# A change to a kernel

A Trainium2 kernel in raw Bass. Each change is traced through the code before it is run; then its result is given, and at the end why.

## The inputs

The reference program's inputs, by name, type and shape:

~~~text
x: float32 [6250, 128]
src: int32 [100000]
dst: int32 [100000]
edge_type_32: int32 [100000]
node_type_16: int32 [6250]
L0_gnn_Wk: float32 [2, 16, 128, 128]
L0_gnn_Wq: float32 [2, 16, 128, 128]
L0_gnn_Wv: float32 [2, 16, 128, 128]
L0_gnn_Wa: float32 [2, 16, 128, 128]
L0_gnn_Watt: float32 [2, 8, 32, 16, 16]
L0_gnn_Wmsg: float32 [2, 8, 32, 16, 16]
L0_gnn_pri: float32 [2, 8, 32]
L0_gnn_skip: float32 [2, 16]
L0_gnn_ln_g: float32 [2, 128]
L0_gnn_ln_b: float32 [2, 128]
L0_gnn_ff_w: float32 [128, 128]
L0_gnn_ff_b: float32 [128]
~~~

## The kernel

This version passes the check below. Parts that the changes do not touch are left out, as marked.

~~~python
import numpy as np
import concourse.bass as bass
from concourse import mybir
from contextlib import ExitStack
P = 128
N, E, D, H, HS, RT, NT, L = 6250, 100000, 128, 8, 16, 32, 16, 2
NTILES = -(-N // P)
NPAD = NTILES * P
SORTED_TILES = NTILES - 1 + NT
GROUP = 4
GROUPS = SORTED_TILES // GROUP
ETILES = -(-E // P)
ROWS_EACH = 7
ECOLS = ROWS_EACH * P
EPARTS = -(-(ETILES + 1) // ROWS_EACH)
EROWS = EPARTS * ROWS_EACH
BLOCK = 32
QUAD = 4
EDGE_QUADS = -(-ETILES // QUAD)
NBLOCKS = -(-(EDGE_QUADS + NTILES - 1) * QUAD // BLOCK)
SLOTS = NBLOCKS * BLOCK
SCOLS = -(-SLOTS // P)
CHUNKS = P // H
PER_CHUNK = BLOCK // CHUNKS
CLEN = PER_CHUNK * P
QPB = BLOCK // QUAD
NQUADS = NBLOCKS * QPB
FIRST_WEIGHED = 4
FIRST_SUMMED = FIRST_WEIGHED + 1
# ... lines 30 to 36 stand in the diff
STEP_WORDS = 4
READY, TILE, READ, WEIGH = range(STEP_WORDS)
ATTEND_STEPS = NBLOCKS * QPB + ADD_LATER
Q_BANK = (1, 2, 4)
Q_AHEAD = len(Q_BANK) - 1
CHAIN_BANK = 3
REL_SCALE, REL_CAST, REL_LEFT, REL_STORE = 6, (8, 11, 14), (10, 13), 5
BIG = 1.0e30
NO_NODE = 8192.0
NO_DST = 20000.0
EPS = 1e-5
X_PART = [0, 0, 0, 1, 1, 1, 2, 2]
W_PART = [0, 1, 2, 0, 1, 2, 0, 1]
PARTS = len(X_PART)
Z_BANK, OUT_BANK = (1, 7), (3, 4)
IN_BANK, QKV_BANK, SPREAD_BANK, TABLE_BANK, TABLE_BANKS = 0, 1, (2, 3), 4, 4
KV_RING = 4
ACT_HEADS = [0, 2, 4, 6, 8, 10, 12, 14, 15]
DVE_HEADS = [k for k in range(2 * H) if k not in ACT_HEADS]
# ... lines 56 to 62 stand in the diff
RHS0 = D - H
SUMC = H + D
NODE_PARTS = (slice(0, 21), slice(21, NTILES - 7), slice(NTILES - 7, NTILES))
PREP_GATES = (0, 2)
FIRST_LATE = NTILES - 7
ZERO_BLOCKS = range(2, 19)
RING = 8
FULL, SPAN = NTILES - 1, 8
NEVER_EMPTY = 5 * SORTED_TILES // SPAN
def gnn_kernel(nc, x, src, dst, etype, ntype, Wk, Wq, Wv, Wa, Watt, Wmsg, pri, skip, ln_g, ln_b, ff_w, ff_b, out):
    F32, I32, BF16 = mybir.dt.float32, mybir.dt.int32, mybir.dt.bfloat16
    ALU, ACT, AX = mybir.AluOpType, mybir.ActivationFunctionType, mybir.AxisListType
    PE_, DVE_ = mybir.EngineType.PE, mybir.EngineType.DVE
    ctx = ExitStack()
    with ctx:
        def sb(name, shape, dt):
            return ctx.enter_context(nc.sbuf_tensor(name, shape, dt))
        def sem(name):
            return ctx.enter_context(nc.semaphore(name))
        def dram(name, shape, dt):
            return nc.dram_tensor(name, shape, dt).ap()
        def bc(ap, axis, n):
            u = ap.unsqueeze(axis)
            shape = list(u.shape)
            shape[axis] = n
            return u.to_broadcast(shape)
        table = dram("relation_table", [N * RT, TABLE_ROW], F32)
        q_dram = dram("q_rows", [NPAD, D], F32)
        agg_dram = dram("aggregated_rows", [SORTED_TILES * P, SUMC], F32)
        agg_nodes = dram("sums_by_node", [NPAD, SUMC], F32)
# ... lines 93 to 97 left out
        w_parts = dram("relation_weight_parts", [L, 2, 3, H, HS, RT * HS], BF16)
# ... lines 99 to 106 left out
        crossing = sb("crossing", [1, SCOLS * P // BLOCK], F32)
        steps = sb("steps", [1, ATTEND_STEPS * STEP_WORDS], I32)
        quad_weighed = sb("quad_weighed", [1, EDGE_QUADS], I32)
# ... lines 110 to 122 left out
        sums = sb("sums", [P, NTILES, SUMC], F32)
# ... lines 124 to 131 left out
        row_words_ = ROW_RING * QUAD * TABLE_ROW
        rows = region[:, 0:row_words_].rearrange("p (r s n) -> p r s n", r=ROW_RING, s=QUAD)
        weighed_rows = region[:, row_words_:row_words_ + WEIGHED_RING * QUAD * SUMC].rearrange("p (r s n) -> p r s n", r=WEIGHED_RING, s=QUAD)
# ... lines 135 to 137 left out
        onehotT = wqf[:, NTILES * D:NTILES * D + len(Q_BANK) * QUAD * P].rearrange("p (r s e) -> p r s e", r=len(Q_BANK), s=QUAD)
# ... lines 139 to 141 left out
        kv_left = spare[:, 6144:6144 + 4 * D].rearrange("p (r k d) -> p r k d", r=2, d=HS)
# ... lines 143 to 145 left out
        rel_p = [[whole[:, at:at + 512].bitcast(BF16) for whole, at in places]
# ... lines 147 to 163 left out
        g_in, o = take(wqf, NT * 4 * D, 2 * GROUP * SUMC, **pairs)
        ring = lambda n, words: dict(pattern="p (r a b) -> p r a b", r=n, a=GROUP, b=words)
        o_in, o = take(region, 0, RING * GROUP * SUMC, **ring(RING, SUMC))
# ... lines 167 to 183 left out
        onehots, o = take(arena, 0, ONEHOT_RING * QUAD * P, "p (r s e) -> p r s e", r=ONEHOT_RING, s=QUAD)
        score, o = take(arena, o, 2 * BLOCK * H, "p (r s h) -> p r s h", r=2, h=H)
        masked, o = take(arena, o, BLOCK * H, "p (i j h) -> p i j h", i=PER_CHUNK, h=H)
# ... lines 187 to 191 left out
        below_max, o = take(arena, o, BLOCK * H, "p (s h) -> p s h", h=H)
        places_words = arena[:, o:o + DST_RING * QUAD * P // 2]
        edge_places = places_words.bitcast(BF16).rearrange("p (r e) -> p r e", r=DST_RING)
        flags, o = take(arena, o + DST_RING * QUAD * P // 2, 4 * CLEN, "p (r k e) -> p r k e", r=2, k=2)
# ... lines 196 to 205 left out
        bank = [ctx.enter_context(nc.psum_tensor(f"bank{i}", [P, 512], F32)) for i in range(8)]
# ... lines 207 to 234 left out
        hn_ready, res_scaled = sem("hn_ready"), sem("res_scaled")
        hnT_psum, hnT_ready, out_psum, out_ready = sem("hnT_psum"), sem("hnT_ready"), sem("out_psum"), sem("out_ready")
        qkv_psum, upper_ready, kvq_ready, spread_ready = sem("qkv_psum"), sem("upper_ready"), sem("kvq_ready"), sem("spread_ready")
        spread_T = [sem(f"spread_T{i}") for i in range(2)]
        spreadT_ready = [sem(f"spreadT_ready{i}") for i in range(2)]
        q_scattered = [sem(f"q_scattered{i}") for i in range(KV_RING)]
        q_in = [sem(f"q_in{i}") for i in range(4)]
        table_psum, stage_act, stage_dve = sem("table_psum"), sem("stage_act"), sem("stage_dve")
        table_stored = [sem(f"table_stored{i}") for i in range(STAGES)]
        rows_in = [sem(f"rows_in{r}") for r in range(ROW_RING)]
        rows_ready = sem("rows_ready")
        onehot_ready, onehotT_ready = sem("onehot_ready"), sem("onehotT_ready")
        places_stored = sem("places_stored")
        places_in = [sem(f"places_in{i}") for i in range(DST_RING)]
        q_psum, prod_ready, score_ready = sem("q_psum"), sem("prod_ready"), sem("score_ready")
        flags_in = [sem(f"flags_in{i}") for i in range(2)]
        masked_ready, masked_T, scans_ready = sem("masked_ready"), sem("masked_T"), sem("scans_ready")
        chunk_rows, carry_ready, carry_T, max_ready, max_T = (sem("chunk_rows"), sem("carry_ready"), sem("carry_T"),
# ... lines 253 to 259 stand in the diff
        act_chain = sem("act_chain")
        passed = sem("passed")
        sums_early, node_sums_stored, agg_stored = sem("sums_early"), sem("node_sums_stored"), sem("agg_stored")
        pa = region_a
        src_i = pa[:, 0:ECOLS].bitcast(I32)
        typ_i = pa[:, 896:896 + ECOLS].bitcast(I32)
        dst_i = pa[:, 1792:1792 + ECOLS + 4].bitcast(I32)
        dst_f = pa[:, 3600:3600 + ECOLS + 4]
        changes = pa[:, 4500:4500 + 2 * ECOLS].rearrange("p (k e) -> p k e", k=2)
        srow = pa[:, 6300:6300 + SCOLS * 3 * P].rearrange("p (c k e) -> p c k e", c=SCOLS, k=3)
        later = wqf[:, NT * 3 * D:]
        key_f = later[:, 0:ECOLS]
        s_loc = later[:, ECOLS:ECOLS + SCOLS * P].rearrange("p (c e) -> p c e", c=SCOLS)
        s_valid = later[:, 1920:1920 + SCOLS * P].rearrange("p (c e) -> p c e", c=SCOLS)
        slot_dt = later[:, 2944:2944 + SCOLS]
        cross_col = later[:, 2952:2952 + SCOLS]
        slot_ready = later[:, 2960:2960 + SCOLS]
        slot_ring = later[:, 2968:2968 + SCOLS]
        quad_last = later[:, 2976:2978]
# ... lines 279 to 347 left out
        block = ctx.enter_context(nc.Block())
        def shifted(i, par, n):
            return i + (par + n) // 2, (par + n) % 2
        def is_pair(i):
            return not isinstance(i, int) or 0 <= i < GROUPS // 2
        class Block:
            def __init__(self, turn, at):
                self.turn, self.at, self.b = turn, at, TURN * turn + at
                self.par, self.half = at % 2, (TURN // 2) * turn + at // 2
                self.known = isinstance(turn, int)
                self.real = not self.known or 0 <= self.b < NBLOCKS
            def shift(self, n):
                return Block(self.turn, self.at + n)
            def quad(self, l, q):
                return self.b * QPB + (l * NQUADS + q)
        def ahead(block_, q, n):
            return (block_, q + n) if q + n < QPB else (block_.shift(1), q + n - QPB)
        def place_of(block_, q, ring):
            return (block_.at * QPB + q) % ring
        def q_place(block_, q):
            return place_of(block_, q, len(Q_BANK))
        def ring_uses(r):
            return len(range(r, EDGE_QUADS, ROW_RING))
        def late_quad(block_, q, first):
            return (block_.shift(-1), q - first) if q >= first else (block_.shift(-2), q - first + QPB)
        def wait(eng, semaphore, value):
            if not (isinstance(value, int) and value <= 0):
                eng.wait_ge(semaphore, value)
        class Chain:
            def __init__(self, eng, semaphore):
                self.eng, self.semaphore, self.n = eng, semaphore, 0
            def step(self, instruction):
                instruction.then_inc(self.semaphore, 1)
                self.n = self.n + 1
                return self.n
            def wait(self, upto=None):
                self.eng.wait_ge(self.semaphore, self.n if upto is None else upto)
        def repeat(eng, count, body, chain=None):
            start = chain.n if chain else 0
            body(0)
            per = (chain.n - start) if chain else 0
            if count > 1:
# ... lines 390 to 421 left out
        def _(sp):
# ... lines 423 to 455 left out
            for h in range(H):
                sp.dma_start(rel_pri[h * HS:(h + 1) * HS, 0, :], pri[0, h:h + 1, :].to_broadcast([HS, RT])).then_inc(rel_in, 16)
# ... lines 458 to 465 left out
            def load_relations(l):
                for k, w in enumerate((Watt, Wmsg)):
                    for h in range(H):
                        sp.dma_start(rel_f[l][h * HS:(h + 1) * HS, k * RT * HS:(k + 1) * RT * HS].rearrange("d (t o) -> d t o", o=HS),
                                     w[l, h].rearrange("t d o -> d t o")).then_inc(rel_in, 16)
                for h in range(H):
                    sp.dma_start(rel_pri[h * HS:(h + 1) * HS, l, :], pri[l, h:h + 1, :].to_broadcast([HS, RT])).then_inc(rel_in, 16)
            def store_parts(l):
                for w in range(3):
                    sp.wait_ge(rel_cast, 3 * l + w + 1)
                    for k in range(2):
                        sp.dma_start(w_parts[l, k, w].rearrange("h d n -> (h d) n"),
                                     rel_p[l][w][:, k * RT * HS:(k + 1) * RT * HS]).then_inc(parts_stored[w], 16)
            def relation_weights(l):
                for w in range(3):
                    sp.wait_ge(parts_stored[w], 32 * (l + 1))
                    for k, s in ((k, s) for s in range(PARTS) if W_PART[s] == w for k in range(2)):
                        sp.dma_start(w_rel[s * HS:(s + 1) * HS, k * H:(k + 1) * H, :],
# ... lines 484 to 486 left out
            def store_node_sums(part):
                sp.dma_start(agg_nodes.rearrange("(c p) d -> p c d", p=P)[:, part], sums[:, part]).then_inc(node_sums_stored, 16)
# ... lines 489 to 527 left out
            def attend(l):
                def load_flags(b):
                    for k in range(2):
                        rows_ = flag_rows[k, bass.ds(b * BLOCK, BLOCK), :]
                        source = bc(rows_.rearrange("(j i) e -> j (i e)", i=PER_CHUNK), 1, H)
                        sp.dma_start(flags[:, b % 2, k, :], source).then_inc(flags_in[b % 2], 16)
                def load_places(b, q):
                    quad = b * QPB + (l * NQUADS + q)
                    wait(sp, onehotT_ready, quad - (DST_RING - 1))
                    source = place_rows[bass.ds(b * BLOCK + q * QUAD, QUAD), :].rearrange("s e -> (s e)")
                    sp.dma_start(edge_places[:, q % DST_RING], bc(source, 0, P)).then_inc(places_in[q % DST_RING], 16)
                def load_block(b):
                    wait(sp, scans_ready, b + (l * NBLOCKS - 1))
# ... lines 541 to 548 left out
                for k, part in enumerate(Q_PARTS):
                    sp.dma_start(q_rows[:, part], q_dram.rearrange("(c p) d -> p c d", p=P)[:, part]).then_inc(q_in[k], 16)
                for par in range(2):
                    sp.wait_ge(stored[par], 16 * HALF_GROUPS * (l + 1))
                def zero_part(k):
                    sp.wait_ge(pool_const, 4)
                    count = SUMC // len(ZERO_BLOCKS)
                    whole = agg_dram.rearrange("(p r) d -> p (r d)", p=P).rearrange("p (k n) -> p k n", n=SORTED_TILES)
                    sp.dma_start(whole[:, k * count:(k + 1) * count], bc(zero_words, 1, count)).then_inc(agg_zeroed, 16)
                for b in range(NBLOCKS):
# ... lines 559 to 562 left out
                sp.wait_ge(rows_ready, EDGE_QUADS * (l + 1))
                load_weights(l + 1)
                if l == 0:
# ... lines 566 to 568 left out
                    sp.wait_ge(sum_added, NQUADS)
# ... lines 570 to 577 left out
        def _(pool):
# ... lines 579 to 592 left out
            def fused(l):
# ... lines 594 to 612 left out
                def split_kv(tile):
# ... lines 614 to 616 left out
                    kv = kvq[:, k, D:3 * D].rearrange("p (k d) -> p k d", d=HS)
# ... lines 618 to 621 left out
                    chain.step(nc.gpsimd.tensor_copy(spread[:, :, 3:6, :], bc(left, 2, 3)))
                    chain.wait()
                    nc.gpsimd.tensor_tensor(spread[:, :, 6:8, :], bc(left, 2, 2), bc(spread[:, :, 3, :], 2, 2),
# ... lines 625 to 664 left out
                    for t in range(GROUP):
                        n = g * GROUP + t
                        pool.indirect_dma_start(out=out, out_offset=bass.IndirectOffsetOnAxis(ap=scatter_node[:, n:n + 1], axis=0),
                                                in_=o_out[:, g % 2, t], in_offset=None, bounds_check=N - 1, oob_is_err=False
                                                ).then_inc(scattered[g % 2], 16)
                for i in range(-2, GROUPS + 2):
                    if 0 <= i - 2 < GROUPS:
                        scatter(i - 2)
                    if i < GROUPS:
                        power(i)
            def attend(l):
                for r in range(STAGES):
                    pool.wait_ge(table_stored[r], 16 * stage_uses(r) * (l + 1))
                def gather(quad):
                    r = quad % ROW_RING
                    if quad >= ROW_RING:
                        read = pool.value_load(quad_weighed[0:1, quad - ROW_RING:quad - ROW_RING + 1], min_val=1, max_val=NQUADS)
                        pool.wait_ge(weighted, read + l * NQUADS)
# ... lines 683 to 688 stand in the diff
                def hand_on(quad):
                    r = quad % ROW_RING
                    pool.wait_ge(rows_in[r], 64 * (quad // ROW_RING + 1 + l * ring_uses(r)))
                    pool.sem_inc(rows_ready, 1)
                def store_sums(c):
                    pool.indirect_dma_start(out=agg_dram, out_offset=bass.IndirectOffsetOnAxis(ap=place_row[:, c:c + 1], axis=0),
                                            in_=sums[:, c], in_offset=None,
# ... lines 696 to 703 stand in the diff
                if l == 0:
                    pool.sem_inc(sums_early, 1)
                    return
                pool.sem_inc(passed, 1)
                pool.wait_ge(agg_zeroed, 16 * len(ZERO_BLOCKS))
                for c in range(FIRST_LATE):
                    store_sums(c)
                pool.wait_ge(sum_added, NQUADS * (l + 1))
                for c in range(FIRST_LATE, NTILES):
                    store_sums(c)
            for l in range(L):
                fused(l)
                attend(l)
            finish()
        @block.scalar
        def _(act):
            chain = Chain(act, act_chain)
            act.wait_ge(type_in, 32)
            for k, w in enumerate((Watt, Wmsg)):
                for h in range(H):
                    act.dma_start(rel_f[0][h * HS:(h + 1) * HS, k * RT * HS:(k + 1) * RT * HS].rearrange("d (t o) -> d t o", o=HS),
# ... lines 725 to 727 left out
            def cast_of(l, n):
# ... lines 729 to 732 left out
                nc.scalar.copy(rel_p[l][n], rel_f[l]).then_inc(rel_cast, 1)
# ... lines 734 to 736 left out
            def layer_constants(l):
                act.wait_ge(layer_const_in, (64, 64 * 2 + 32)[l])
                nc.scalar.activation(alpha_t[:, :], alpha_t[:, :], ACT.Exp, scale=-1.0).then_inc(alpha_exp, 1)
# ... lines 740 to 746 left out
            def fused(l):
                if l:
                    layer_constants(0)
                def evict(tile, heads):
                    r, stored_ = stage_free(l, tile)
                    wait(act, table_stored[r], stored_)
                    for k in heads:
                        act.wait_ge(table_psum, 2 * H * (l * TILES + tile.n) + k + 1)
                        nc.scalar.copy(stage[:, r, :, k * HS:(k + 1) * HS],
                                       bank[TABLE_BANK + k % TABLE_BANKS][:, :].rearrange("p (t o) -> p t o", t=RT)).then_inc(stage_act, 1)
                def turn_hn(tile):
                    act.wait_ge(hnT_psum, l * GROUPS + tile.g + 1)
                    wait(act, qkv_psum, l * TILES + tile.n)
                    nc.scalar.copy(g_hnT, by_tile(bank[SPREAD_BANK[1]])).then_inc(hnT_ready, 1)
                def keep_qkv(tile):
# ... lines 762 to 764 left out
                    heads = bank[QKV_BANK][:, D:3 * D].rearrange("p (k d) -> p k d", d=HS)
                    nc.scalar.copy(x_spread[:, tile.par, :, 0:3, :], bc(heads, 2, 3)).then_inc(upper_ready, 1)
                    wait(act, spread_ready, l * TILES + tile.n + 1 - KV_RING)
                    wait(act, q_scattered[tile.k], 16 * (tile.n // KV_RING) + 16 * (TILES // KV_RING) * l)
                    nc.scalar.copy(kvq[:, tile.k], bank[QKV_BANK][:, 0:3 * D]).then_inc(kvq_ready, 1)
                def turn_in(tile):
                    act.wait_ge(inT_psum, tile.g + 1)
                    wait(act, z_psum, tile.g)
                    nc.scalar.copy(g_inT, by_tile(bank[IN_BANK])).then_inc(inT_ready, 1)
# ... lines 774 to 809 left out
            def finish():
# ... lines 811 to 818 left out
                def turn_in(g):
                    act.wait_ge(inT_psum, GROUPS + g + 1)
                    wait(act, z_psum, GROUPS + g - 1 if g >= 2 else 0)
                    nc.scalar.copy(o_inT[:, g % 2], by_tile(bank[0])).then_inc(inT_ready, 1)
# ... lines 823 to 847 left out
                    if real(i + 1):
                        centre(i + 1)
                    if real(i + 3):
                        turn_in(i + 3)
                    if real(i + 1):
                        turn_hn(i + 1)
                    if real(i + 3):
                        scale_o_res(i + 3)
                        gate(i + 3)
                    if real(i - 1):
                        normalise(i - 1)
            def attend(l):
                def mark(block_, q):
                    quad, at = block_.quad(l, q), place_of(block_, q, ONEHOT_RING)
                    wait(act, sum_psum, quad - (ONEHOT_RING - 1))
                    for s in range(QUAD):
                        chain.step(nc.scalar.activation(onehots[:, at, s], iota_free[:, :], ACT.Abs,
                                                        bias=minus_dst[:, bass.ds(block_.b * BLOCK + (q * QUAD + s), 1)]))
                    chain.wait()
                    nc.scalar.activation(onehots[:, at], onehots[:, at], ACT.Relu, scale=-1.0, bias=1.0).then_inc(onehot_ready, 1)
# ... lines 868 to 879 stand in the diff
                        act.wait_ge(lower_ready, before.b + (l * NBLOCKS + 1))
                        nc.scalar.activation(lower[:, :], lower[:, :], ACT.Exp).then_inc(lower_exp, 1)
                    if marked[0].real:
                        mark(*marked)
                def block_of(block_):
                    for q in range(QPB):
                        step(block_, q)
                for par in range(2):
                    act.wait_ge(stored[par], 16 * HALF_GROUPS * (l + 1))
                block_of(Block(0, 0))
                block_of(Block(0, 1))
                start = chain.n
                for j in range(TURN):
                    block_of(Block(0, 2 + j))
                per = chain.n - start
                with act.Fori(1, TURNS) as i:
                    chain.n = i * per + start
                    for j in range(TURN):
                        block_of(Block(i, 2 + j))
                chain.n = start + per * TURNS
                for at in range(2 + TURN * TURNS, NBLOCKS + 1):
                    block_of(Block(0, at))
                for q in range(FIRST_WEIGHED):
                    step(Block(0, NBLOCKS + 1), q)
# ... lines 904 to 908 left out
        def _(pe):
# ... lines 910 to 930 left out
            def turn_columns(k):
                pe.wait_ge(slot_copied, SCOLS + k)
                each = P // QUAD
                for n, columns in enumerate(((slot_dt, slot_ready), (slot_ring,))[k]):
                    for c in range(SCOLS):
                        at = n * SLOT_ROWS + c * each
                        ins = nc.tensor.matmul(bank[IN_BANK][0:1, at:at + each], columns[:, c:c + 1], ident[:, ::QUAD], start=True, stop=True)
                if k == 1:
                    each = P // BLOCK
                    for c in range(SCOLS):
                        at = SLOT_ROWS + c * each
                        ins = nc.tensor.matmul(bank[IN_BANK][0:1, at:at + each], cross_col[:, c:c + 1], ident[:, ::BLOCK], start=True, stop=True)
                    for c in range(2):
                        at, count = SLOT_ROWS + SCOLS * each + c * P, min(P, EDGE_QUADS - c * P)
                        ins = nc.tensor.matmul(bank[IN_BANK][0:1, at:at + count], quad_last[:, c:c + 1], ident[:, 0:count], start=True, stop=True)
# ... lines 946 to 951 left out
            def fused(l):
# ... lines 953 to 955 left out
                def build(tile, heads):
                    for k in heads:
# ... lines 958 to 960 left out
                        semaphore, each, at = evicted((k - TABLE_BANKS) % (2 * H))
                        wait(pe, semaphore, used * each + (at + 1))
                        nc.tensor.matmul(bank[TABLE_BANK + k % TABLE_BANKS][:, :], x_spreadT[:, k, :], w_rel[:, k, :],
                                         start=True, stop=True).then_inc(table_psum, 1)
                def turn_hn(tile, before):
# ... lines 966 to 969 left out
                    wait(pe, spreadT_ready[1], l * TILES + before.n + 1)
# ... lines 971 to 988 left out
                def turn_in(tile):
                    pe.wait_ge(in_ready, tile.g + 1)
                    wait(pe, z_used, tile.g)
                    for t in range(GROUP):
                        ins = nc.tensor.transpose(bank[IN_BANK][:, t * P:(t + 1) * P], g_in[:, tile.gpar, t, H:SUMC], ident[:, :])
# ... lines 994 to 1034 left out
            def finish():
                pe.wait_ge(weights_in, 16 * (6 + 8 + 3))
                pe.wait_ge(layer_const_in, 64 * L + 32)
                bias_row = bc(row_const[0:1, 2, :], 1, GROUP)
                def turn_in(g):
                    pe.wait_ge(in_ready, GROUPS + g + 1)
                    pe.wait_ge(inT_ready, GROUPS + g)
                    for t in range(GROUP):
                        ins = nc.tensor.transpose(bank[0][:, t * P:(t + 1) * P], o_in[:, g % RING, t, H:SUMC], ident[:, :])
# ... lines 1044 to 1075 left out
                        spread_bias(i + 1)
                        project_out(i + 1)
            def attend(l):
                def slot_tile(b, q):
                    at = b * (QPB * STEP_WORDS) + ((q + ADD_LATER) * STEP_WORDS + TILE)
                    _, tiles = nc.values_load_multi_w_load_instructions(
                        steps[0:1, bass.ds(at, 1)], engines=[PE_], min_val=0, max_val=NTILES - 1,
                        skip_runtime_bounds_check_because="a count of comparisons with 48 tile numbers")
                    return tiles[0]
                def fetch_q(block_, q, tile):
                    quad = block_.quad(l, q)
                    pe.wait_ge(onehotT_ready, quad + 1)
                    wait(pe, score_ready, quad - Q_AHEAD)
                    at = q_place(block_, q)
                    for s in range(QUAD):
                        ins = nc.tensor.matmul(bank[Q_BANK[at]][:, s * D:(s + 1) * D], onehotT[:, at, s],
                                               q_rows[:, bass.ds(tile, 1), :].rearrange("p a n -> p (a n)"), start=True, stop=True)
                    ins.then_inc(q_psum, 1)
# ... lines 1094 to 1103 stand in the diff
                    before = block_.shift(-1)
                    turn_no = before.b + (l * NBLOCKS + 1)
                    if before.real and q == FIRST_SUMMED:
                        pe.wait_ge(cross_ready, turn_no)
                        nc.tensor.matmul(bank[CHAIN_BANK][:, 0:H], cross_hot[:, :], lower[:, :], start=True, stop=True).then_inc(rescale_psum, 1)
                    late = late_quad(block_, q, FIRST_SUMMED)
                    if late[0].real:
                        sum_quad(*late)
                    if block_.real:
                        coming = ahead(block_, q, Q_AHEAD)
                        if coming[0].real:
                            fetch_q(*coming, slot_tile(block_.b, q + Q_AHEAD))
                    if not before.real:
                        return
                    if q == 0:
                        pe.wait_ge(masked_ready, turn_no)
                        for n in range(PER_CHUNK):
                            ins = nc.tensor.transpose(bank[CHAIN_BANK][:, n * P:(n + 1) * P],
# ... lines 1122 to 1155 left out
                for at in range(2 + TURN * TURNS, NBLOCKS + 1):
                    block_of(Block(0, at))
                for q in range(FIRST_SUMMED):
                    step(Block(0, NBLOCKS + 1), q)
# ... lines 1160 to 1164 left out
        def _(dve):
# ... lines 1166 to 1170 left out
            def scale_relations(l):
                dve.wait_ge(rel_in, 16 * 3 * H * (l + 1))
                link(v.tensor_scalar(rel_pri[:, l], rel_pri[:, l], HS ** -0.5, None, ALU.mult))
                att = rel_f[l][:, 0:RT * HS].rearrange("p (t o) -> p t o", o=HS)
                v.tensor_tensor(att, att, bc(rel_pri[:, l], 2, HS), ALU.mult).then_inc(rel_scaled, 1)
# ... lines 1176 to 1197 left out
            link(v.tensor_single_scalar(last_i, last_i, QUAD - 1, ALU.bitwise_and))
            link(v.tensor_copy(not_last, last_i))
            link(v.tensor_scalar(not_last, not_last, float(QUAD - 1), NO_DST, ALU.is_lt, ALU.mult))
# ... lines 1201 to 1215 left out
            link(v.tensor_tensor(onehot_t, bc(nt_f, 1, NT), bc(type_no[:, :], 2, NTILES), ALU.is_equal))
# ... lines 1217 to 1223 left out
            link(v.tensor_tensor(last_cmp, bc(quad_end, 1, NTILES - 1), bc(bound_row, 2, ROWS_EACH), ALU.is_lt))
# ... lines 1225 to 1236 left out
            link(v.tensor_tensor(ranks, ranks, bc(base_t, 2, NTILES), ALU.add))
            link(v.tensor_tensor(keep, ranks, bc(full_end, 2, NTILES), ALU.is_gt))
            link(v.tensor_tensor(keep, keep, bc(last_of, 2, NTILES), ALU.mult))
# ... lines 1240 to 1261 left out
            chain.step(v.tensor_scalar(slot_starts, starts, float(QUAD), None, ALU.mult))
            link(v.tensor_copy(slot_no, slot_i))
            v.tensor_copy(slots_done[:, :], done[0:1, 0:L])
            link(v.tensor_tensor(slot_cmp, bc(slot_no, 2, NTILES - 1), bc(slot_starts, 1, SCOLS), ALU.is_ge))
            link(v.tensor_reduce(slot_dt, slot_cmp, AX.X, ALU.add))
            link(v.scalar_tensor_tensor(slot_et, slot_dt, -float(QUAD), slot_no, ALU.mult, ALU.add))
# ... lines 1268 to 1270 left out
            tiles_free = bc(tile_at, 1, NTILES)
            chain.step(v.tensor_tensor(hot_tile, tiles_free, bc(tile_of_node, 2, SORTED_TILES), ALU.is_equal))
            chain.wait()
            dve.sem_inc(hot_hi_ready, 1)
            v.tensor_tensor(hot_hi[:, :, 0], hot_tile, bc(tile_plus, 2, SORTED_TILES), ALU.mult)
            for first, last in zip(HOT_PARTS, HOT_PARTS[1:] + (NTILES,)):
                v.tensor_tensor(hot_lo[:, first:last], bc(iota_free[:, :], 1, last - first), bc(part_of_node[:, first:last], 2, P),
# ... lines 1278 to 1293 left out
            link(v.tensor_tensor(type_cmp, bc(tile_at, 2, NT), bc(first_tile, 1, SORTED_TILES), ALU.is_ge))
# ... lines 1295 to 1321 left out
            link(v.scalar_tensor_tensor(slot_quad, slot_no, 1.0 / QUAD, slot_dt, ALU.mult, ALU.subtract))
            link(v.tensor_scalar(slot_quad, slot_quad, float(EDGE_QUADS - 1), None, ALU.min))
# ... lines 1324 to 1329 left out
            link(v.tensor_tensor(quad_cmp, bc(slot_no[:, 0:2], 2, NTILES - 1), bc(bounds, 1, 2), ALU.subtract))
# ... lines 1331 to 1334 left out
            link(v.tensor_tensor(s_loc, srow[:, :, 0, :], bc(slot_base, 2, P), ALU.subtract))
# ... lines 1336 to 1354 left out
            def keep_columns(k):
# ... lines 1356 to 1360 left out
                else:
                    v.tensor_copy(words[:, 0:NQUADS, READ], bank[IN_BANK][0:1, 0:NQUADS])
                    v.tensor_copy(words[:, WEIGH_LATER:WEIGH_LATER + NQUADS, WEIGH], bank[IN_BANK][0:1, 0:NQUADS])
                    at = SLOT_ROWS + SCOLS * P // BLOCK
                    v.tensor_copy(crossing[:, :], bank[IN_BANK][0:1, SLOT_ROWS:at])
                    ins = v.tensor_copy(quad_weighed[:, :], bank[IN_BANK][0:1, at:at + EDGE_QUADS])
                ins.then_inc(slot_copied, 1)
            def layer_constants(l):
# ... lines 1369 to 1371 left out
                v.tensor_tensor(tile_is_type, bc(type_of_tile[:, :], 2, NT), bc(type_no[:, :], 1, SORTED_TILES), ALU.is_equal)
                link(v.reciprocal(alpha_t[:, :], alpha_t[:, :]))
                link(v.tensor_tensor(tile_is_type, tile_is_type, bc(alpha_t[:, :], 1, SORTED_TILES), ALU.mult))
# ... lines 1375 to 1378 left out
            def divide(messages, total):
                link(v.tensor_scalar(total, total, 1e-30, None, ALU.max))
                link(v.reciprocal(total, total))
                v.tensor_tensor(messages, messages, bc(total, 3, HS), ALU.mult).then_inc(in_ready, 1)
# ... lines 1383 to 1391 left out
            def fused(l):
                if l:
                    layer_constants(0)
                def evict(tile, heads):
                    r, stored_ = stage_free(l, tile)
                    wait(dve, table_stored[r], stored_)
                    for k in heads:
                        dve.wait_ge(table_psum, 2 * H * (l * TILES + tile.n) + k + 1)
                        v.tensor_copy(stage[:, r, :, k * HS:(k + 1) * HS],
# ... lines 1401 to 1406 left out
                def divide_in(tile):
                    dve.wait_ge(agg_in[tile.gpar], 64 * (tile.g // 2) + 64)
                    divide(g_in[:, tile.gpar, :, H:SUMC].rearrange("p t (h o) -> p t h o", h=H), g_in[:, tile.gpar, :, 0:H])
# ... lines 1410 to 1437 left out
                def scale(tile):
                    chain.wait()
                    chain.step(v.tensor_tensor(g_h, g_h, bc(row_const[:, 0, :], 1, GROUP), ALU.mult))
                def offset(tile):
# ... lines 1442 to 1444 left out
                    v.tensor_tensor(g_hn[:, tile.gpar], g_h, bc(row_const[:, 1, :], 1, GROUP), ALU.add).then_inc(hn_ready, 1)
# ... lines 1446 to 1487 left out
            def finish():
                layer_constants(1)
                def divide_in(g):
                    dve.wait_ge(rows_loaded[g % RING], ring_use(g))
                    divide(o_in[:, g % RING, :, H:SUMC].rearrange("p t (h o) -> p t h o", h=H), o_in[:, g % RING, :, 0:H])
# ... lines 1493 to 1535 left out
            def attend(l):
                def multiply(block_, q, ready, read):
                    quad = block_.quad(l, q)
                    dve.wait_ge(rows_ready, ready + l * EDGE_QUADS)
                    dve.wait_ge(q_psum, quad + 1)
                    fetched = bank[Q_BANK[q_place(block_, q)]][:, :].rearrange("p (s d) -> p s d", s=QUAD)
                    v.tensor_tensor(fetched, fetched,
                                    rows[:, bass.ds(read, 1), :, 0:D].rearrange("p r s d -> p (r s) d"), ALU.mult).then_inc(prod_ready, 1)
                def turned(block_, q):
                    quad = block_.quad(l, q)
                    dve.wait_ge(places_in[q % DST_RING], 16 * (block_.b * (QPB // DST_RING)) + 16 * (l * NBLOCKS * (QPB // DST_RING) + q // DST_RING + 1))
                    wait(dve, q_psum, quad - Q_AHEAD)
                    flat = onehotT[:, q_place(block_, q)].rearrange("p s e -> p (s e)")
                    v.tensor_scalar(flat, edge_places[:, q % DST_RING], row_no[:, 0:1], None, ALU.is_equal).then_inc(onehotT_ready, 1)
                def head_sums(block_, q):
                    quad = block_.quad(l, q)
                    dve.wait_ge(prod_ready, quad + 1)
                    v.tensor_reduce(score[:, block_.par, q * QUAD:(q + 1) * QUAD, :],
                                    bank[Q_BANK[q_place(block_, q)]][:, :].rearrange("p (s h o) -> p s h o", s=QUAD, h=H),
                                    AX.X, ALU.add).then_inc(score_ready, 1)
# ... lines 1556 to 1563 stand in the diff
                    _, words = nc.values_load_multi_w_load_instructions(
                        steps[0:1, bass.ds(at, count)], engines=[DVE_], min_val=0, max_val=most,
                        skip_runtime_bounds_check_because="counts of comparisons with 48 tile limits, and places in a ring of 20")
                    return words
                def rows_read(block_, q):
                    at = block_.b * (QPB * STEP_WORDS) + (q * STEP_WORDS + READY)
                    return dve.value_load(steps[0:1, bass.ds(at, 1)], min_val=1, max_val=EDGE_QUADS)
                def add(block_, q, tile):
                    quad = block_.quad(l, q)
# ... lines 1573 to 1579 stand in the diff
                    wait(dve, sum_added, b * QPB + l * NQUADS)
                    total = sums[:, bass.ds(tile, 1), :].rearrange("p a n -> p (a n)")
                    chain.step(v.tensor_tensor(total[:, 0:H], total[:, 0:H], rescale[:, :], ALU.mult))
                    messages = total[:, H:SUMC].rearrange("p (h o) -> p h o", h=H)
                    link(v.tensor_tensor(messages, messages, bc(rescale[:, :], 2, HS), ALU.mult))
                def find_maxima(block_, q, place):
                    b, old, half = block_.b + 1, block_.par, block_.half
                    before = b + (l * NBLOCKS - 1)
                    if (q, place) == (0, 0):
                        dve.wait_ge(score_ready, b * QPB + l * NQUADS)
                        v.tensor_tensor(masked[:, :].rearrange("p i j h -> p j i h"), score[:, old].rearrange("p (j i) h -> p j i h", i=PER_CHUNK),
                                        bc(invalid[:, bass.ds(b * BLOCK - BLOCK, BLOCK)].rearrange("p (j i) -> p j i", i=PER_CHUNK), 3, H),
                                        ALU.add).then_inc(masked_ready, 1)
                    if (q, place) == (0, 1):
                        dve.wait_ge(flags_in[old], half * 32 + 32 * (l * HALVES[old] + 1))
                        chain.step(v.tensor_tensor_scan(first_seg[:, :], flags[:, old, 0, :], flags[:, old, 0, :], 0.0, ALU.min, ALU.min))
                    if (q, place) == (0, 3):
                        chain.step(v.tensor_tensor_scan(last_seg[:, ::-1], flags[:, old, 1, ::-1], flags[:, old, 1, ::-1], 0.0, ALU.min, ALU.min))
                    if (q, place) == (1, 0):
                        dve.wait_ge(masked_T, before + 1)
# ... lines 1600 to 1603 left out
                    if (q, place) == (2, 0):
                        dve.wait_ge(chunk_rows, before + 1)
                        got = bank[CHAIN_BANK][0:1, :].rearrange("o (k h j) -> o k h j", k=4, h=H)
                        for n in range(2):
                            at = 1 - n
                            chain.step(v.tensor_copy(carry_in[0:1, n, :, :, at:at + CHUNKS], got[:, 2 * n:2 * n + 2]))
# ... lines 1610 to 1613 left out
                        chain.step(v.tensor_tensor_scan(row(carry_out[0:1, 0]), row(carry_in[0:1, 0, 1]), row(carry_in[0:1, 0, 0]),
                                                        -BIG, ALU.add, ALU.max))
                        chain.step(v.tensor_tensor_scan(row(carry_out[0:1, 1])[:, ::-1], row(carry_in[0:1, 1, 1])[:, ::-1],
                                                        row(carry_in[0:1, 1, 0])[:, ::-1], -BIG, ALU.add, ALU.max))
                    if (q, place) == (2, 2):
                        chain.wait()
                        chain.step(v.tensor_copy(carry_rows[0:1, 0], carry_out[0:1, 0, :, 0:CHUNKS].rearrange("o h j -> o j h")))
                        v.tensor_copy(carry_rows[0:1, 1], carry_out[0:1, 1, :, 1:CHUNKS + 1].rearrange("o h j -> o j h")
                                      ).then_inc(carry_ready, 1)
                    if (q, place) == (3, 0):
                        dve.wait_ge(carry_T, before + 1)
                        chain.step(v.tensor_copy(chunk_carry[:, :], bank[CHAIN_BANK][:, 0:2]))
                    if (q, place) == (3, 1):
                        chain.wait()
                        chain.step(v.scalar_tensor_tensor(edge_max[:, :], first_seg[:, :], chunk_carry[:, 0:1], bwd[:, :], ALU.add, ALU.max))
                    if (q, place) == (3, 2):
                        chain.wait()
                        v.scalar_tensor_tensor(edge_max[:, :], last_seg[:, :], chunk_carry[:, 1:2], edge_max[:, :], ALU.add,
# ... lines 1632 to 1637 stand in the diff
                                        ALU.subtract).then_inc(below_ready, 1)
                        chain.step(v.tensor_tensor(lower[:, :], carry_in[0:1, 0, 0, :, 0], bank[CHAIN_BANK][0:1, 0:H], ALU.subtract))
                        v.tensor_copy(carried[:, :], carry_out[0:1, 0, :, CHUNKS])
                        v.tensor_scalar(cross_hot[:, :], iota_free[0:1, :], crossing[:, bass.ds(b - 1, 1)], None, ALU.is_equal)
                    if (q, place) == (4, 1):
                        chain.wait()
                        v.tensor_scalar(lower[:, :], lower[:, :], 0.0, None, ALU.min).then_inc(lower_ready, 1)
                    if (q, place) == (4, 3):
                        dve.wait_ge(lower_exp, before + 1)
                        v.tensor_scalar(lower[:, :], lower[:, :], -1.0, None, ALU.add).then_inc(cross_ready, 1)
                def step(block_, q):
                    late, weigh_next = late_quad(block_, q, FIRST_ADDED), late_quad(block_, q, FIRST_WEIGHED)
                    adding, weighing, before = late[0].real, weigh_next[0].real, block_.shift(-1)
                    if block_.real:
                        multiply(block_, q, rows_read(block_, q), step_words(block_, q, READ, 1, ROW_RING - 1)[0])
                    if adding:
                        tile = step_words(block_, q, TILE, 1, NTILES - 1)[0]
                    if adding and q == FIRST_ADDED:
                        scale_crossing(before.b, tile)
                    weigh_place = 0 if not block_.real and q != FIRST_WEIGHED else 3
                    for place in range(4):
# ... lines 1659 to 1667 left out
                        if before.real:
                            find_maxima(before, q, place)
# ... lines 1670 to 1688 left out
                for at in range(2 + TURN * TURNS, NBLOCKS + 1):
                    block_of(Block(0, at))
                for q in range(FIRST_ADDED):
                    step(Block(0, NBLOCKS + 1), q)
                dve.wait_ge(sum_added, NQUADS * (l + 1))
# ... lines 1694 to 1714 left out
~~~

## The check

Each version is built for the chip and then run in the instruction-level simulator with its race detector on. The run must end, and the outputs must be finite and agree with the reference within bounds. A version can fail by a data race, a semaphore race, a deadlock, NaN or inf, wrong values, a read of memory that it has not written, or a refusal by the build. The simulator fills memory that was never written with NaN and refuses most reads of bytes that still belong to an earlier tile.

## Change 1, to the kernel above

~~~diff
--- before.py
+++ after.py
@@ -30,7 +30,7 @@
 FIRST_ADDED = FIRST_SUMMED + 1
 TURN = 6
 TURNS = (NBLOCKS - 4) // TURN
-ONEHOT_RING, DST_RING, SUM_RING = 3, 4, 4
+ONEHOT_RING, DST_RING, SUM_RING = 3, 4, 3
 ROW_RING, WEIGHED_RING = 20, 6
 HALVES = (-(-NBLOCKS // 2), NBLOCKS // 2)
 WEIGH_LATER, ADD_LATER = QPB + FIRST_WEIGHED, QPB + FIRST_ADDED
@@ -56,7 +56,7 @@
 STAGES = 3
 SLOT_TILE = 24
 SLOT_ROWS = SCOLS * P // QUAD
-SUM_BANK = (5, 6, 7, 0)
+SUM_BANK, EXP_BANK = (5, 6, 7), 0
 TABLE_ROW = 2 * D
 HOT_PARTS = (0, 25)
 PREP_COLUMNS = 11264
@@ -253,7 +253,7 @@
                                                               sem("max_ready"), sem("max_T"))
         below_ready, exp_ready, lower_ready, rescale_psum = (sem("below_ready"), sem("exp_ready"), sem("lower_ready"),
                                                              sem("rescale_psum"))
-        lower_exp = sem("lower_exp")
+        lower_exp, exp_kept = sem("lower_exp"), sem("exp_kept")
         cross_ready = sem("cross_ready")
         weighted, sum_psum, sum_added = sem("weighted"), sem("sum_psum"), sem("sum_added")
         z_used, norm_ready = sem("z_used"), sem("norm_ready")
@@ -683,6 +683,8 @@
                         pool.sem_inc(passed, 1)
                     for s in range(QUAD):
                         n = quad * QUAD + s
+                        if s == QUAD // 2 and quad >= 2:
+                            hand_on(quad - 2)
                         pool.indirect_dma_start(out=rows[:, r, s], out_offset=None, in_=table,
                                                 in_offset=bass.IndirectOffsetOnAxis(ap=key_of[:, n:n + 1], axis=0)
                                                 ).then_inc(rows_in[r], 16)
@@ -696,8 +698,7 @@
                                             bounds_check=P * SORTED_TILES - 1, oob_is_err=False).then_inc(agg_stored, 16)
                 for quad in range(EDGE_QUADS):
                     gather(quad)
-                    if quad >= 1:
-                        hand_on(quad - 1)
+                hand_on(EDGE_QUADS - 2)
                 hand_on(EDGE_QUADS - 1)
                 early_done = pool.value_load(slots_done[0:1, l:l + 1], min_val=FIRST_LATE, max_val=L * NQUADS)
                 pool.wait_ge(sum_added, early_done)
@@ -868,12 +869,15 @@
                 def exponentials(block_, q):
                     wait(act, sum_psum, block_.quad(l, q) - (WEIGHED_RING - 1))
                     nc.scalar.activation(weighed_rows[:, place_of(block_, q, WEIGHED_RING), :, 0:H], below_max[:, q * QUAD:(q + 1) * QUAD, :],
-                                         ACT.Exp).then_inc(exp_ready, 1)
+                                         ACT.Exp).then_inc(exp_kept, 1)
                 def step(block_, q):
                     marked = late_quad(block_, q, FIRST_WEIGHED)
                     before = block_.shift(-1)
                     if q == FIRST_WEIGHED and before.real:
                         act.wait_ge(below_ready, before.b + (l * NBLOCKS + 1))
+                        wait(act, weighted, before.quad(l, 0))
+                        nc.scalar.activation(bank[EXP_BANK][:, 0:BLOCK * H].rearrange("p (s h) -> p s h", s=BLOCK), below_max[:, :, :],
+                                             ACT.Exp).then_inc(exp_ready, 1)
                     if marked[0].real:
                         exponentials(*marked)
                     if q == FIRST_WEIGHED and before.real:
@@ -1094,10 +1098,11 @@
                 def sum_quad(block_, q):
                     quad, at, weighed_at = block_.quad(l, q), place_of(block_, q, ONEHOT_RING), place_of(block_, q, WEIGHED_RING)
                     pe.wait_ge(onehot_ready, quad + 1)
+                    pe.wait_ge(exp_kept, quad + 1)
                     pe.wait_ge(weighted, quad + 1)
                     wait(pe, sum_added, quad - (SUM_RING - 1))
                     for s in range(QUAD):
-                        ins = nc.tensor.matmul(bank[SUM_BANK[q % SUM_RING]][:, 0:SUMC], onehots[:, at, s],
+                        ins = nc.tensor.matmul(bank[SUM_BANK[place_of(block_, q, SUM_RING)]][:, 0:SUMC], onehots[:, at, s],
                                                weighed_rows[:, weighed_at, s, :], start=(s == 0), stop=(s == QUAD - 1))
                     ins.then_inc(sum_psum, 1)
                 def step(block_, q):
@@ -1556,8 +1561,10 @@
                 def weigh(block_, q, read):
                     part = weighed_rows[:, place_of(block_, q, WEIGHED_RING)]
                     msg = rows[:, bass.ds(read, 1), :, D:2 * D].rearrange("p r s (h o) -> p (r s) h o", h=H)
-                    dve.wait_ge(exp_ready, block_.quad(l, q) + 1)
-                    v.tensor_tensor(part[:, :, H:SUMC].rearrange("p s (h o) -> p s h o", h=H), msg, bc(part[:, :, 0:H], 3, HS),
+                    dve.wait_ge(exp_ready, block_.b + (l * NBLOCKS + 1))
+                    wait(dve, sum_psum, block_.quad(l, q) - (WEIGHED_RING - 1))
+                    v.tensor_tensor(part[:, :, H:SUMC].rearrange("p s (h o) -> p s h o", h=H), msg,
+                                    bc(bank[EXP_BANK][:, q * QUAD * H:(q + 1) * QUAD * H].rearrange("p (s h) -> p s h", s=QUAD), 3, HS),
                                     ALU.mult).then_inc(weighted, 1)
                 def step_words(block_, q, first, count, most):
                     at = block_.b * (QPB * STEP_WORDS) + (q * STEP_WORDS + first)
@@ -1573,7 +1580,7 @@
                     dve.wait_ge(sum_psum, quad + 1)
                     wait(dve, sum_added, quad)
                     total = sums[:, bass.ds(tile, 1), :].rearrange("p a n -> p (a n)")
-                    v.tensor_tensor(total, total, bank[SUM_BANK[q % SUM_RING]][:, 0:SUMC], ALU.add).then_inc(sum_added, 1)
+                    v.tensor_tensor(total, total, bank[SUM_BANK[place_of(block_, q, SUM_RING)]][:, 0:SUMC], ALU.add).then_inc(sum_added, 1)
                 def scale_crossing(b, tile):
                     dve.wait_ge(rescale_psum, b + (l * NBLOCKS + 1))
                     link(v.tensor_scalar(rescale[:, :], bank[CHAIN_BANK][:, 0:H], 1.0, None, ALU.add))
@@ -1632,6 +1639,7 @@
                                                ALU.max).then_inc(max_ready, 1)
                     if (q, place) == (4, 0):
                         dve.wait_ge(max_T, before + 1)
+                        wait(dve, exp_kept, block_.quad(l, 0))
                         by_half = lambda ap: ap.rearrange("p (j i) h -> p i j h", i=PER_CHUNK)
                         v.tensor_tensor(by_half(below_max[:, :, :]), masked[:, :],
                                         bank[CHAIN_BANK][:, 0:CLEN].rearrange("p (i j h) -> p i j h", i=PER_CHUNK, h=H),
~~~

### Trace

1. The hunks, in order.
- `SUM_RING` goes from 4 to 3.
- `SUM_BANK` becomes (5, 6, 7), and `EXP_BANK = 0` is new.
- A semaphore `exp_kept` is added.
- Pool: `hand_on(quad - 2)` moves inside `gather`, before the third DMA of a quad. After the loop, `hand_on(EDGE_QUADS - 2)` precedes the last one.
- ACT: the per-quad exp into `weighed_rows[..., 0:H]` now increments `exp_kept`. One exp per block goes into bank 0, columns 0 to 255, and increments `exp_ready`.
- PE: `sum_quad` also waits on `exp_kept`, and its bank is indexed by `place_of`.
- DVE `weigh`: waits on a per-block `exp_ready` and on `sum_psum`, and reads the factor from bank 0.
- DVE `add`: bank by `place_of`.
- DVE `find_maxima` (4, 0): waits on `exp_kept` before overwriting `below_max`.

2. Constants. NTILES = 49, ETILES = 782, EDGE_QUADS = 196, NBLOCKS = ceil(244*4/32) = 31, QPB = 8, NQUADS = 248, TURNS = 27 // 6 = 4. With T = 8b + q, `late_quad(.., 4)` gives (b-1, q-4) or (b-2, q+4), which is T-12 both ways. Summing is T-13 and adding is T-14.

3. Does the three-bank ring keep its index across the `Fori`? One turn is 6 blocks, or 48 quads, and 48 % 3 = 0. `place_of` uses `at*8 + q`, which is congruent to the true quad. Block 2, q 0 is quad 16, bank index 1; block 8, q 0 is quad 64, index 1. PE and DVE use the same expression. With the old `q % 3`, quads 7 and 8 would give 1 and 0 where the ring needs 1 and 2, so the `place_of` form is needed, and it is present. Layer 1 restarts at index 0: quad 248 then uses bank 5. Layer 0's quad 247 (247 % 3 = 1) used bank 6, and DVE ends each layer with `dve.wait_ge(sum_added, NQUADS * (l + 1))`. Within a layer, PE writes the bank of quad n after `sum_added >= n-2`, so add n-3 has finished with that bank. Closed.

4. Can bank 0 be overwritten while DVE reads it? ACT at step (b, 4) executes `wait(act, weighted, before.quad(l, 0))`. For b = 2 that is weighted >= 8, so all quads of block 0 are weighed. DVE weighs quad 7 at its step (2, 3). DVE reads block 1 only after `exp_ready >= 2`. Both orders rest on increments attached to the engine instructions, as the Trainium skill's PSUM page requires. For layer 1, block 0 the wait is 248. Closed inside the loop.

5. Bank 0 against its users outside attend. In `fused`, PE transposes into `bank[IN_BANK]` and ACT itself copies them out after `inT_psum`. `turn_columns` writes bank 0 and DVE's `keep_columns` reads it before DVE enters attend; ACT's first exp waits on `below_ready`, raised by DVE later in its FIFO. Afterwards, PE's last `sum_quad` waits for `weighted` 248 of the layer, so PE's next write to bank 0 follows all DVE reads, which follow the ACT write. PE's Q banks are 1, 2, 4 and the chain bank is 3, so nothing else in attend that is printed uses 0. Some fused lines are left out; these orders do not need them.

6. Operand legality. The ACT output is [128, 32, 8] fp32, 1024 bytes, within one 2 KiB bank; `below_max` has the same shape. The factor slice for q = 7 is columns 224 to 255, viewed [128, 4, 8] and broadcast to [128, 4, 8, 16]. `msg` is [128, 4, 8, 16] in SBUF, so only one tensor input is in PSUM, which the Trainium skill's PSUM page allows VectorE. ScalarE writing 4-byte elements to PSUM is legal too.

7. `weighed_rows` has two writers. ACT writes 0:H after `sum_psum >= quad - 5`; DVE writes H:SUMC after the same value. Formerly DVE inherited that from ACT's per-quad exp; the new per-block `exp_ready` does not carry it, and the added wait replaces it. The ring is 6: quad 6 waits for sum_psum 1, so quad 0 has been read. PE waits for both `exp_kept` and `weighted` at quad + 1, so all 136 columns exist before the matmul. The first DVE write of a layer still follows ACT's `stored` waits through `exp_ready`. Closed.

8. `below_max`: can DVE overwrite it while ACT still reads it? In `find_maxima(before, ..)`, the wait is `exp_kept >= before.quad(l, 0)`. At DVE step (2, 4) that is 8: all per-quad exps of block 0. The block-wide exp of block 0 stands earlier in ACT's FIFO and DVE has already waited on its `exp_ready` to weigh. The other direction is `below_ready`, waited on by ACT before both kinds of read. Closed.

9. Do the new waits form a cycle? Take step (2, 4), T = 20.
- DVE place 0 wants `exp_kept` 8. ACT does quad 7 at step (2, 3), needing sum_psum 2, so quads 0 and 1.
- PE sums quad 1 at T = 14 with weighted 2, from DVE step 13.
- ACT's block exp at T = 20 wants weighted 8 (DVE step 19) and `below_ready` 2 (DVE step 20, place 0).
- DVE's weigh of quad 8 follows at place 3, since the block is real. The `lower_exp` wait at (4, 3) needs ACT's exp and `exponentials` of quad 8, which needs sum_psum 3 (PE step 15).

Every edge goes to an earlier point. For the ring of 3, PE at T sums T-13 and wants add T-16, made in DVE step T-2. DVE step T-2 needs q_psum of quad T-2, which PE fetched at step T-4. ACT's marks at T want sum_psum T-14, so the sum of T-15, done at PE step T-2. In the tail, Block 32 runs q 0..3 on ACT, giving `exp_kept` for quads 244 to 247. No cycle is found.

10. Pool hand-on. For quads 2 to 195 the loop hands on 0 to 193, then 194 and 195: 196 in order, none twice. Is the delay dangerous with the row ring of 20? `gather(e)` for e >= 20 waits for the last weighing of e-20. That weighing is 12 slots after its multiply, and the DVE has then needed edge quads no later than about e-8. Before `gather(e)` blocks, quads through e-3 have been handed on (at the middle of `gather(e-1)`). Repeated quads at tile limits only lower that need. The rows_in value 64*(quad // 20 + 1 + ..) cannot be met by the next use of the slot, which is 18 quads later. No printed line waits on `passed`, so nothing printed rests on it.

11. Values. Both exps use the same function and the same `below_max`, so numerators and denominators agree. `exp_ready` counts 31 per layer, matching `before.b + l*NBLOCKS + 1`; `exp_kept` counts 248 per layer, matching `quad + 1`. Left-out lines could hold another user of `exp_ready`; none is printed.

12. Weighing. The riskiest access is the ACT write of bank 0 beside DVE's reads of it; `wait(act, weighted, before.quad(l, 0))` and the per-block `exp_ready` close it. The waits that the old per-quad `exp_ready` implied all reappear. No failing access is found in the printed lines, so the forecast is a pass, with the residual risk in the unseen lines around bank 0 and in the Pool order.

Verdict before the run: it passes the check (chance of passing: 83 in 100).

### Result

The version passed the check. It also gave the right result on a Trainium2 chip.

## Why change 1 passed

A near version failed with a data race:

~~~text
PsumBankConflict: PSUM bank conflict (core 0): DVE READ(bank0) and the earlier Activation READ(bank0) both use PSUM bank 0, partitions 0-31, and nothing orders them: the earlier instruction is Activation instruction #745 and engine DVE is only synchronized with Activation instructions through #744.
Prior Instruction I-16123 : ACT TensorCopy wait:S[exp_ready]>=1 out=[dt.float32@region_set+20480:[[24576, 128], [136, 4], [1, 8]]] in=[dt.float32@bank0_set:[[512, 128], [1, 32]]]  update:S[exp_kept]++1
[cut]
~~~

From that version to this one (the hunks that bear on the fault; 2 others are left out):

~~~diff
--- before.py
+++ after.py
@@ -870,9 +868,7 @@
                     nc.scalar.activation(onehots[:, at], onehots[:, at], ACT.Relu, scale=-1.0, bias=1.0).then_inc(onehot_ready, 1)
                 def exponentials(block_, q):
-                    at = place_of(block_, q, WEIGHED_RING)
                     wait(act, sum_psum, block_.quad(l, q) - (WEIGHED_RING - 1))
-                    nc.scalar.activation(exps_of(at), below_max[:, q * QUAD:(q + 1) * QUAD, :], ACT.Exp).then_inc(exp_ready, 1)
-                    act.wait_ge(exp_ready, block_.quad(l, q) + 1)
-                    nc.scalar.copy(weighed_rows[:, at, :, 0:H], exps_of(at)).then_inc(exp_kept, 1)
+                    nc.scalar.activation(weighed_rows[:, place_of(block_, q, WEIGHED_RING), :, 0:H], below_max[:, q * QUAD:(q + 1) * QUAD, :],
+                                         ACT.Exp).then_inc(exp_kept, 1)
                 def step(block_, q):
                     marked = late_quad(block_, q, FIRST_WEIGHED)
@@ -880,4 +876,7 @@
                     if q == FIRST_WEIGHED and before.real:
                         act.wait_ge(below_ready, before.b + (l * NBLOCKS + 1))
+                        wait(act, weighted, before.quad(l, 0))
+                        nc.scalar.activation(bank[EXP_BANK][:, 0:BLOCK * H].rearrange("p (s h) -> p s h", s=BLOCK), below_max[:, :, :],
+                                             ACT.Exp).then_inc(exp_ready, 1)
                     if marked[0].real:
                         exponentials(*marked)
@@ -1563,7 +1562,8 @@
                     part = weighed_rows[:, place_of(block_, q, WEIGHED_RING)]
                     msg = rows[:, bass.ds(read, 1), :, D:2 * D].rearrange("p r s (h o) -> p (r s) h o", h=H)
-                    dve.wait_ge(exp_ready, block_.quad(l, q) + 1)
+                    dve.wait_ge(exp_ready, block_.b + (l * NBLOCKS + 1))
+                    wait(dve, sum_psum, block_.quad(l, q) - (WEIGHED_RING - 1))
                     v.tensor_tensor(part[:, :, H:SUMC].rearrange("p s (h o) -> p s h o", h=H), msg,
-                                    bc(exps_of(place_of(block_, q, WEIGHED_RING)), 3, HS),
+                                    bc(bank[EXP_BANK][:, q * QUAD * H:(q + 1) * QUAD * H].rearrange("p (s h) -> p s h", s=QUAD), 3, HS),
                                     ALU.mult).then_inc(weighted, 1)
                 def step_words(block_, q, first, count, most):
~~~

The easiest place to break is PSUM bank 0, which ACT and DVE share. The deciding rule is in the Trainium skill's PSUM page and in the message: two engines on one bank and quadrant must be ordered, even read against read.

In the near version, ACT wrote a quad's exps to bank 0, incremented `exp_ready`, then read them back with `nc.scalar.copy(weighed_rows[:, at, :, 0:H], exps_of(at))`. DVE's `weigh` waited only on `exp_ready`, so its read had no order with that copy. The message shows this: the prior instruction is the TensorCopy (#745) that reads bank 0 and updates `exp_kept`, while DVE is synchronized only through #744, likely the exp.

Here the per-quad exp goes straight from `below_max` to `weighed_rows`, `ACT.Exp).then_inc(exp_kept, 1)`, so ACT never reads bank 0 in the printed attend code. Its only access there is the one write per block. `wait(act, weighted, before.quad(l, 0))` places that write after every DVE read of the previous block, and `dve.wait_ge(exp_ready, block_.b + (l * NBLOCKS + 1))` places DVE's reads after it. `below_max` is read until the last quad's exp, and the per-block `exp_ready` no longer tells DVE that this exp is done, so `wait(dve, exp_kept, block_.quad(l, 0))` guards its overwrite.

The trace in hindsight. The forecast was right. Step 4 decided it: at block step b = 2, ACT waits for `weighted` 8, and quad 7 is weighed at DVE step (2, 3), so block 0's reads end before block 1's exps are written. Step 8 closes the reuse of `below_max`, and step 7 the wait that the per-block `exp_ready` no longer implies. The trace did not name the read-against-read conflict that the near version met; that pair does not arise here, since ACT only writes bank 0 in the printed attend code. The result settles, for the run made, the doubts left open in steps 5 and 11, which touched left-out lines: other users of bank 0 and other users of `exp_ready`.

To carry over. When one engine's PSUM result is shared with a second engine, list every access of both engines to that bank, reads included. Check that a semaphore orders each pair: a wait on the producing write does not cover the producer's own later read-back.
